# A change to a kernel

A Trainium2 kernel in raw Bass for eight cores. Each change is traced through the code before it is run; then its result is given, and at the end why.

## The inputs

From the reference program:

~~~python
kernel_name = 'mk_seq_preln_d1_jaxref_1024_644334'
def setup_inputs(seed: int = 0):
    np.random.seed(seed)
    _w = jnp.asarray
    def _L0_attn_setup():
        import jax, jax.numpy as jnp
        import numpy as np
        B, S, D = (4, 4096, 1024)
        key = jax.random.key(seed)
        ks = jax.random.split(key, 7)
        scale = 1.0 / np.sqrt(D)
        return {'x': jax.random.normal(ks[0], (B, S, D), dtype=jnp.float32), 'Wk': jax.random.normal(ks[1], (D, D), dtype=jnp.float32) * scale, 'bk': jax.random.normal(ks[2], (D,), dtype=jnp.float32) * scale, 'Wv': jax.random.normal(ks[3], (D, D), dtype=jnp.float32) * scale, 'bv': jax.random.normal(ks[4], (D,), dtype=jnp.float32) * scale, 'Wq': jax.random.normal(ks[5], (D, D), dtype=jnp.float32) * scale, 'bq': jax.random.normal(ks[6], (D,), dtype=jnp.float32) * scale}
    _L0_attn_in = _L0_attn_setup()
    def _L0_ffn_setup():
        import jax, jax.numpy as jnp
        import numpy as np
        MODEL_DIM = 1024
        HIDDEN = 2048
        NUM_GROUPS = 2
        EXPERTS_PER_GP = 4
        NUM_EXPERTS = NUM_GROUPS * EXPERTS_PER_GP
        TOP_K = 2
        B, T = (2, 2048)
        def _swiglu(x):
            a, b = jnp.split(x, 2, axis=-1)
            return jax.nn.silu(a) * b
        key = jax.random.key(seed)
        ks = jax.random.split(key, 7)
        s = 0.02
        return {'x': jax.random.normal(ks[0], (B, T, MODEL_DIM), jnp.float32), 'w_in': jax.random.normal(ks[1], (HIDDEN * 2, MODEL_DIM), jnp.float32) * s, 'w_out': jax.random.normal(ks[2], (MODEL_DIM, HIDDEN), jnp.float32) * s, 'w1': jax.random.normal(ks[3], (HIDDEN * 2, MODEL_DIM), jnp.float32) * s, 'w2': jax.random.normal(ks[4], (NUM_EXPERTS, MODEL_DIM, HIDDEN), jnp.float32) * s, 'wg': jax.random.normal(ks[5], (NUM_GROUPS, MODEL_DIM), jnp.float32) * s, 'we': jax.random.normal(ks[6], (NUM_EXPERTS, MODEL_DIM), jnp.float32) * s, 'gb': jnp.zeros((NUM_GROUPS,), jnp.float32), 'eb': jnp.zeros((NUM_EXPERTS,), jnp.float32)}
    _L0_ffn_in = _L0_ffn_setup()
    _d = {
        "L0_attn_x": _L0_attn_in["x"],
        "L0_attn_Wk": _L0_attn_in["Wk"],
        "L0_attn_bk": _L0_attn_in["bk"],
        "L0_attn_Wv": _L0_attn_in["Wv"],
        "L0_attn_bv": _L0_attn_in["bv"],
        "L0_attn_Wq": _L0_attn_in["Wq"],
        "L0_attn_bq": _L0_attn_in["bq"],
        "L0_ffn_w_in": _L0_ffn_in["w_in"],
        "L0_ffn_w_out": _L0_ffn_in["w_out"],
        "L0_ffn_w1": _L0_ffn_in["w1"],
        "L0_ffn_w2": _L0_ffn_in["w2"],
        "L0_ffn_wg": _L0_ffn_in["wg"],
        "L0_ffn_we": _L0_ffn_in["we"],
        "L0_ffn_gb": _L0_ffn_in["gb"],
        "L0_ffn_eb": _L0_ffn_in["eb"],
    }
    _x0 = _d["L0_attn_x"]
    _d["L0_attn_x"] = jax.random.normal(jax.random.fold_in(jax.random.key(seed), 1), (4, 8192, 1024), dtype=_x0.dtype)
    del _x0
    return _d
~~~

## The kernel

This version passes the check below. Parts that the changes do not touch are left out, as marked.

~~~python
import math
from collections import deque
from contextlib import ExitStack
import numpy as np
import ml_dtypes
import concourse.bass as bass
import concourse.mybir as mybir
from concourse.bass_utils import run_bass_kernel_spmd
F32 = mybir.dt.float32
BF16 = mybir.dt.bfloat16
I32 = mybir.dt.int32
ALU = mybir.AluOpType
ACTF = mybir.ActivationFunctionType
AX = mybir.AxisListType
BF = ml_dtypes.bfloat16
D = 1024
# ... lines 17 to 21 left out
C0 = 1.0 / 32.0
CLASSES = ((0, 1), (0, 2), (0, 3), (1, 3), (1, 2), (2, 3),
           (4, 5), (4, 6), (4, 7), (5, 7), (5, 6), (6, 7))
def _chunkmaj(a, p=128):
    R, C = a.shape
    return np.ascontiguousarray(
        a.reshape(R // p, p, C).transpose(1, 0, 2).reshape(p, (R // p) * C)
# ... lines 29 to 44 stand in the diff
    c = 1.0 / (N * math.sqrt(D))
    g[0, :] = c
    g[1:512, :] = math.sqrt(2.0) * np.cos(angn[1:512, :]) * c
    g[512, :] = alt[0:512] * c
    g[513:1024, :] = -math.sqrt(2.0) * np.sin(angn[1:512, :]) * c
    return {
        "ft": _chunkmaj(ft.astype(np.float32).astype(BF)),
        "gmat": _chunkmaj(g.astype(np.float32).astype(BF)),
        "ident": np.eye(128, dtype=np.float32),
        "ltri": np.triu(np.ones((128, 128), dtype=np.float32)),
# ... lines 55 to 58 left out
def build_nc(T=4096, TP=4096):
    assert T == 4096 and TP == 4096
    NT = T // 128
    NPT = TP // 128
    nc = bass.Bass("TRN2", target_bir_lowering=False)
    x_d = nc.dram_tensor("x", [T, D], F32, kind="ExternalInput")
    xp_d = nc.dram_tensor("xp", [TP, D], F32, kind="ExternalInput")
    mask_d = nc.dram_tensor("mask", [128, 1], F32, kind="ExternalInput")
    wk_d = nc.dram_tensor("Wk", [128, 8 * D], F32, kind="ExternalInput")
    wv_d = nc.dram_tensor("Wv", [128, 8 * D], F32, kind="ExternalInput")
    wq_d = nc.dram_tensor("Wq", [128, 8 * D], F32, kind="ExternalInput")
# ... lines 70 to 76 stand in the diff
    wia_d = nc.dram_tensor("w_inT_a", [16, 128, D], F32, kind="ExternalInput")
    wib_d = nc.dram_tensor("w_inT_b", [16, 128, D], F32, kind="ExternalInput")
    w1a_d = nc.dram_tensor("w1T_a", [16, 128, D], F32, kind="ExternalInput")
    w1b_d = nc.dram_tensor("w1T_b", [16, 128, D], F32, kind="ExternalInput")
    wo_d = nc.dram_tensor("w_outT", [128, 16 * D], F32, kind="ExternalInput")
    w2_d = nc.dram_tensor("w2T", [NE, 128, 16 * D], F32, kind="ExternalInput")
    wg_d = nc.dram_tensor("wgT", [128, 80], F32, kind="ExternalInput")
    gb_d = nc.dram_tensor("gbeb", [128, 10], F32, kind="ExternalInput")
    out_d = nc.dram_tensor("out", [T, D], F32, kind="ExternalOutput")
    x1s_d = nc.dram_tensor("x1s", [T, D], F32)
    hi_d = nc.dram_tensor("hi_s", [T, D], BF16)
    hs_d = nc.dram_tensor("hs_s", [NT, 128, 16, 128], BF16)
    y0_d = nc.dram_tensor("y0_s", [T, D], F32)
    rec_d = nc.dram_tensor("rec_s", [T, 16], F32)
    PE, DVE, ACT, SP, PL = nc.tensor, nc.vector, nc.scalar, nc.sync, nc.gpsimd
    with ExitStack() as glob:
        sem = lambda name: glob.enter_context(nc.semaphore(name))
        def at(name, kb, shape, dt):
            return nc.alloc_sbuf_tensor_at(name, shape, dt, offset=SB0 + int(kb * 1024))
        cofs = [204 * 1024]
        def cst(name, shape, dt):
            n = shape[1] * (2 if dt == BF16 else 4)
            o = cofs[0]
            cofs[0] += (n + 31) // 32 * 32
            assert SB0 + cofs[0] <= 229368
            return nc.alloc_sbuf_tensor_at(name, shape, dt, offset=SB0 + o)
        id_b = cst("id_b", [128, 128], BF16)
        lt_b = cst("lt_b", [128, 128], BF16)
        one_b = cst("one_b", [128, 128], BF16)
# ... lines 106 to 113 stand in the diff
        wg_b = cst("wg_b", [128, 80], BF16)
        gbb = cst("gbb", [128, 10], F32)
        stats = cst("stats", [128, 12], F32)
        aggr = cst("aggr", [128, 4], F32)
        rcol = cst("rcol", [128, 4], F32)
        nrm = cst("nrm", [128, 4], F32)
        qsc = cst("qsc", [128, 4], F32)
        st2 = cst("st2", [128, 12], F32)
        ag2 = cst("ag2", [128, 4], F32)
        rc2 = cst("rc2", [128, 4], F32)
        fl = cst("fl", [128, 8], I32)
        code = cst("code", [128, 4 * NT], I32)
        pos_i = cst("pos_i", [128, NT], I32)
        tok_i = cst("tok_i", [128, NT], I32)
        P = [glob.enter_context(nc.psum_tensor(f"P{i}", [128, D], F32)) for i in range(4)]
        hiT = at("hiT", 0, [128, 8 * T], BF16)
        hiT3 = hiT.ap().rearrange("p (dc n) -> p dc n", dc=8)
        s_cst = sem("s_cst")
        s_ini = sem("s_ini")
        CST = 128
        DVE.memset(one_b[:, :], 1.0)
        DVE.memset(eps_c[:, :], 1e-5)
        DVE.memset(negc[:, :], -C0)
        DVE.drain()
        DVE.engine_nop().then_inc(s_ini, 1)
        ACT.wait_ge(s_ini, 1)
# ... lines 140 to 146 stand in the diff
        sv_mt = sem("sv_mt")
        st_o = sem("st_o")
        sc_cc = sem("sc_cc")
        sx = [sem(f"sx{i}") for i in range(6)]
        cnt_sp = {0: 0, 1: 0, 2: 0, 3: 0}
        ld_need = {}
        ss = [sem(f"ss{i}") for i in range(2)]
        st_f = sem("st_f")
        sc_f = sem("sc_f")
# ... lines 156 to 158 left out
        sv_ln = sem("sv_ln")
# ... lines 160 to 169 left out
        st_m = sem("st_m")
        sc_m = sem("sc_m")
# ... lines 172 to 186 left out
        with ExitStack() as stA:
            wtk_b = at("wtk_b", 64, [128, 8 * D], BF16)
            wtv_b = at("wtv_b", 80, [128, 8 * D], BF16)
            wtq_b = at("wtq_b", 96, [128, 8 * D], BF16)
            ps_tr, ps_kv, ps_q, ps_id = P
            psA16 = ps_tr[:, 0:512].bitcast(BF16)
            psB16 = ps_tr[:, 512:1024].bitcast(BF16)
            xf = at("xf", 144, [128, 4 * D], F32)
            xln_b = at("xln_b", 160, [128, 2 * D], BF16)
# ... lines 196 to 275 stand in the diff
                PL.dma_start(wg_b[:, :], wg_d[:, :]).then_inc(s_cst, 16)
# ... lines 277 to 284 stand in the diff
                GTOT = NPT + NT
                def xsrc(g):
                    return xf[:, (g % 4) * D:(g % 4 + 1) * D]
                def sp_load(g):
                    if g >= 4:
                        SP.wait_ge(sv_td, g - 3)
                    ap = xp_t[g] if g < NPT else x_t[g - NPT]
# ... lines 292 to 295 left out
                def d_stats(g):
# ... lines 297 to 299 left out
                    DVE.drain()
                    DVE.bn_aggr(aggr[:, 2 * (g % 2):2 * (g % 2) + 2], stats[:, :])
                    DVE.drain()
                    DVE.engine_nop().then_inc(sv_st, 1)
                def a_lnexp(g):
                    r = g % 2
                    ACT.wait_ge(sv_st, g + 1)
                    if g >= 2:
                        ACT.wait_ge(sv_ln, g - 1)
                    ACT.activation(rcol[:, 2 * r + 1:2 * r + 2], aggr[:, 2 * r + 1:2 * r + 2],
                                   ACTF.Ln, bias=eps_c[:, 0:1])
                    ACT.drain()
                    ACT.activation(rcol[:, 2 * r:2 * r + 1], rcol[:, 2 * r + 1:2 * r + 2],
                                   ACTF.Exp, scale=-0.5)
                    ACT.drain()
                    ACT.activation(m2c[:, r:r + 1], aggr[:, 2 * r:2 * r + 1], ACTF.Identity,
                                   scale=rcol[:, 2 * r:2 * r + 1], bias=negc[:, 0:1])
                    ACT.drain()
                    ACT.nop().then_inc(sc_ln, 1)
                def d_apply(g):
                    r = g % 2
                    DVE.wait_ge(sc_ln, g + 1)
                    if g < NPT:
                        dst = xln_all[:, g * D:(g + 1) * D]
                    else:
                        t = g - NPT
                        if t >= 2:
                            DVE.wait_ge(st_xT, t - 1)
                        dst = xln_b[:, r * D:(r + 1) * D]
                    DVE.tensor_scalar(dst, xsrc(g), rcol[:, 2 * r:2 * r + 1], m2c[:, r:r + 1],
                                      ALU.mult, ALU.subtract)
                    DVE.drain()
                    DVE.engine_nop().then_inc(sv_ln, 1)
                    if g < NPT:
                        DVE.engine_nop().then_inc(sv_td, 1)
                def ln_chain(g):
# ... lines 336 to 361 stand in the diff
                    mi.then_inc(st_mt, 1)
                    DVE.wait_ge(st_mt, r + 1)
                    DVE.tensor_copy(
                        m_sb.ap().rearrange("p (q n) -> p q n", q=8)[:, r + 1:8, r * 128:(r + 1) * 128],
                        b[:, 0:(7 - r) * 128].rearrange("p (q n) -> p q n", n=128)).then_inc(sv_mt, 1)
                def p_trX(t):
                    PE.wait_ge(sv_ln, NPT + t + 1)
# ... lines 369 to 373 left out
                    for cc in range(8):
                        mi = PE.matmul(ps_kv[:, cc * 128:(cc + 1) * 128],
                                       xl[:, cc * 128:(cc + 1) * 128], id_b[:, :],
                                       start=True, stop=True)
                    mi.then_inc(st_xT, 1)
                def a_evacX(t):
# ... lines 380 to 382 left out
                    ACT.copy(xT_b[:, (t % 2) * D:(t % 2 + 1) * D], ps_kv[:, :]).then_inc(sc_xT, 1)
                def _pj(ps, xt, wt, dc, h):
                    return PE.matmul(ps[:, 512 * h:512 * (h + 1)],
# ... lines 386 to 388 left out
                def p_projK(t):
                    PE.wait_ge(sc_xT, t + 1)
                    xt = xT_b[:, (t % 2) * D:(t % 2 + 1) * D]
                    for dc in range(8):
                        for h in range(2):
                            mi = _pj(ps_kv, xt, wtk_b, dc, h)
                    mi.then_inc(st_k, 1)
                def p_projQ(t, h):
# ... lines 397 to 399 left out
                    for dc in range(8):
                        mi = _pj(ps_q, xt, wtq_b, dc, h)
                    if h == 1:
                        mi.then_inc(st_q, 1)
                def a_evacK(t):
# ... lines 405 to 407 left out
                    ACT.copy(kvs_b[:, 0:D], ps_kv[:, :]).then_inc(sc_k, 1)
                def p_projV(t):
                    if t == 0:
                        PE.wait_ge(sv_cr, 1)
                    elif t == 1:
                        PE.wait_ge(sc_v, 2)
                    elif t >= 2:
                        PE.wait_ge(sv_x1, t - 1)
                    xt = xT_b[:, (t % 2) * D:(t % 2 + 1) * D]
                    for h in range(2):
                        for dc in range(8):
                            mi = _pj(ps_id, xt, wtv_b, dc, h)
                        mi.then_inc(st_v, 1)
                def a_evacV(t):
                    for h in range(2):
# ... lines 423 to 429 stand in the diff
                    DVE.tensor_mul(t4, pa[:, 512:1024], pb[:, 0:512])
                    if half is not None:
                        DVE.wait_ge(*half)
# ... lines 433 to 442 stand in the diff
                    if t >= 2:
                        DVE.wait_ge(st_cm, t - 1)
                    cmul(kv_b[:, (t % 2) * D:(t % 2 + 1) * D],
                         kvs_b[:, 0:D], kvs_b[:, D:2 * D], (sc_v, 2 * t + 2))
                    DVE.engine_nop().then_inc(sv_kv, 1)
                def p_cum(t):
                    PE.wait_ge(sv_kv, t + 1)
# ... lines 450 to 457 left out
                    for h in range(2):
                        PE.matmul(ps_tr[:, 512 * h:512 * (h + 1)], e127[:, :],
                                  cqs_b[:, 512 * h:512 * (h + 1)], start=True, stop=False)
                        mi = PE.matmul(ps_tr[:, 512 * h:512 * (h + 1)], lt_b[:, :],
                                       kv[:, 512 * h:512 * (h + 1)], start=False, stop=True)
                    mi.then_inc(st_cm, 1)
                def a_evacCQ(t):
                    ACT.wait_ge(st_cm, t + 1)
                    ACT.wait_ge(st_q, t + 1)
                    if t >= 1:
                        ACT.wait_ge(sv_q1, t)
                    ACT.copy(cqs_b[:, 0:D], ps_tr[:, :]).then_inc(sc_cc, 1)
                    ACT.copy(cq2_b[:, :], ps_q[:, :]).then_inc(sc_cq, 1)
                def d_queried(t):
                    DVE.wait_ge(sc_cc, t + 1)
                    DVE.wait_ge(sc_cq, t + 1)
# ... lines 474 to 480 stand in the diff
                    if t >= 1:
                        ACT.wait_ge(sv_sc, t)
                    ACT.activation(sq_f[:, :], qd_b[:, :], ACTF.Square, accum_out=nrm[:, 0:1])
                    ACT.drain()
                    ACT.activation(nrm[:, 1:2], nrm[:, 0:1], ACTF.Ln)
                    ACT.drain()
                    ACT.activation(nrm[:, 2:3], nrm[:, 1:2], ACTF.Exp, scale=0.5)
                    ACT.drain()
                    ACT.nop().then_inc(sc_nm, 1)
                def d_qsc(t):
                    r = 2 * (t % 2)
                    DVE.wait_ge(sc_nm, t + 1)
                    DVE.tensor_scalar(nrm[:, 3:4], nrm[:, 2:3], 1e-9, None, ALU.add)
                    DVE.drain()
                    DVE.reciprocal(qsc[:, r:r + 1], nrm[:, 3:4])
                    DVE.drain()
                    DVE.tensor_scalar(qsc[:, r + 1:r + 2], qsc[:, r:r + 1], -1.0, None, ALU.mult)
                    DVE.drain()
                    DVE.engine_nop().then_inc(sv_sc, 1)
                def p_trQ(t):
                    PE.wait_ge(sv_q1, t + 1)
                    PE.wait_ge(sc_cq, t + 1)
                    for cc in range(8):
                        mi = PE.transpose(psA16[:, cc * 128:(cc + 1) * 128],
                                          qd_b[:, cc * 128:(cc + 1) * 128], id_b[:, :])
                    mi.then_inc(st_qT, 1)
                def a_evacQn(t):
# ... lines 508 to 510 left out
                    ACT.copy(qT_b[:, :], psA16).then_inc(sc_qT, 1)
                def p_idft(t):
# ... lines 513 to 519 left out
                    for h in range(2):
                        for i, fc in enumerate((0, 1, 4, 5)):
                            fc += 2 * h
                            mi = PE.matmul(ps_id[:, 512 * h:512 * (h + 1)],
# ... lines 524 to 526 left out
                    mi.then_inc(st_id, 1)
                def d_x1(t):
                    g = NPT + t
# ... lines 530 to 535 left out
                    ev = ps_id[:, 0:512].rearrange("p (o n) -> p o n", o=1).broadcast_to((128, 2, 512))
                    od = ps_id[:, 512:1024]
                    DVE.scalar_tensor_tensor(x1.rearrange("p (o n) -> p o n", o=2), ev,
                                             qsc[:, r:r + 1],
                                             xsrc(g).rearrange("p (o n) -> p o n", o=2),
                                             ALU.mult, ALU.add)
                    DVE.drain()
                    DVE.scalar_tensor_tensor(x1[:, 0:512], od, qsc[:, r:r + 1], x1[:, 0:512],
                                             ALU.mult, ALU.add)
                    DVE.scalar_tensor_tensor(x1[:, 512:1024], od, qsc[:, r + 1:r + 2],
                                             x1[:, 512:1024], ALU.mult, ALU.add)
                    DVE.drain()
# ... lines 548 to 552 left out
                a_lnexp(0)
                d_stats(1)
                ntile = [0]
                def ln_step():
                    pt = ntile[0]
                    ntile[0] += 1
                    sp_load(pt + 3)
                    d_apply(pt)
# ... lines 561 to 621 stand in the diff
                    if dc >= 2:
                        PE.wait_ge(sv_m, dc - 1)
                    for c8 in range(8):
                        for h in range(2):
                            mi = PE.matmul(psG[:, 512 * h:512 * (h + 1)],
                                           m_sb[:, c8 * D + dc * 128: c8 * D + (dc + 1) * 128],
                                           wtv_b[:, c8 * D + 512 * h: c8 * D + 512 * (h + 1)],
                                           start=(c8 == 0), stop=(c8 == 7))
                    mi.then_inc(st_o, 1)
# ... lines 631 to 636 left out
                    DVE.drain()
                    DVE.engine_nop().then_inc(sv_m, 1)
                def osum(dc):
                    PE.wait_ge(sv_m, dc + 1)
                    q = (dc % 2) * 2048
                    for j in range(4):
                        mi = PE.matmul(acc_ps[j], one_b[:, :], hh[:, q + j * 512:q + (j + 1) * 512],
                                       start=(dc == 0), stop=(dc == 7))
                    mi.then_inc(st_o, 1)
                diag(0)
                for dc in range(8):
                    if dc < 7:
                        diag(dc + 1)
                    osum(dc)
# ... lines 651 to 661 stand in the diff
                DVE.engine_nop().then_inc(sv_cr, 1)
            gm_b = at("gm_b", 112, [128, 8 * 512], BF16)
            PL.wait_ge(sc_f, 24)
            PL.dma_start(gm_b[:, :], gm_d[:, :]).then_inc(s_gm, 16)
            qd_b = at("qd_b", 128, [128, D], BF16)
            qT_b = at("qT_b", 132, [128, D], BF16)
            prod = at("prod", 134, [128, 4 * 512], BF16)
            kv_b = at("kv_b", 138, [128, 2 * D], BF16)
            kvs_b = at("kvs_b", 174, [128, 2 * D], BF16)
            x1_sb = at("x1_sb", 182, [128, 2 * D], F32)
            sq_f = at("sq_f", 168, [128, D], F32)
            hi_b = [at("hi0_b", 172, [128, D], BF16), at("hi1_b", 180, [128, D], BF16)]
            cq2_b = at("cq2_b", 178, [128, D], BF16)
            hi_t = hi_d.ap().rearrange("(n p) d -> n p d", p=128)
            def d_st2(t):
# ... lines 677 to 680 left out
                DVE.drain()
                DVE.bn_aggr(ag2[:, 2 * r:2 * r + 2], st2[:, :])
                DVE.drain()
                DVE.engine_nop().then_inc(sv_l2, 1)
            def a_ln2(t):
# ... lines 686 to 689 left out
                ACT.activation(rc2[:, 2 * r + 1:2 * r + 2], ag2[:, 2 * r + 1:2 * r + 2],
                               ACTF.Ln, bias=eps_c[:, 0:1])
                ACT.drain()
                ACT.activation(rc2[:, 2 * r:2 * r + 1], rc2[:, 2 * r + 1:2 * r + 2],
                               ACTF.Exp, scale=-0.5)
                ACT.drain()
                ACT.nop().then_inc(sc_l2, 1)
            def d_hi(t):
# ... lines 698 to 702 left out
                DVE.tensor_scalar(hi_b[r][:, :], x1_sb[:, r * D:(r + 1) * D],
                                  ag2[:, 2 * r:2 * r + 1], rc2[:, 2 * r:2 * r + 1],
                                  ALU.subtract, ALU.mult)
                DVE.drain()
                DVE.engine_nop().then_inc(sv_hi, 1)
            def p_trH(t, bank=psB16):
# ... lines 709 to 711 left out
                for cc in range(8):
                    mi = PE.transpose(bank[:, cc * 128:(cc + 1) * 128],
                                      hi_b[r][:, cc * 128:(cc + 1) * 128],
                                      id_b[:, :])
                mi.then_inc(st_hT, 1)
            def a_evacH(t, bank=psB16):
                ACT.wait_ge(st_hT, t + 1)
                ACT.copy(hiT3[:, :, t * 128:(t + 1) * 128],
                         bank.rearrange("p (dc n) -> p dc n", dc=8)).then_inc(sc_hT, 1)
# ... lines 721 to 733 left out
            for t in range(NT):
                g = NPT + t
# ... lines 736 to 816 left out
        gT = at("gT", 64, [128, 16 * 2048], BF16)
        wo_b = at("wo_b", 128, [128, 16 * D], BF16)
        x1r = at("x1r", 160, [128, 4 * D], F32)
        gat = at("gat", 176, [128, 3 * D], BF16)
        recs = at("recs", 182, [128, NT * 16], F32)
        wir = at("wir", 184, [128, 4 * 2 * D], BF16)
        WS = (4 * D, 6 * D, 0, 2 * D)
        sil = at("sil", 200, [128, 4 * 512], BF16)
        hst = [at(f"hst{i}", 64 + 16 * i, [128, NT * 256], BF16) for i in range(2)]
        wR = at("wR", 0, [128, 160 * 512], BF16)
        hsr = at("hsr", 64, [128, 4 * 2048], BF16)
        acc = at("acc", 160, [128, 4 * D], F32)
# ... lines 829 to 837 left out
        def bc(ap, k):
            return ap.broadcast_to((128, NT, k))
# ... lines 840 to 874 left out
        def dv(f, hand=False):
            def run():
                i = f()
                DVE.drain()
# ... lines 879 to 884 left out
        def build_routing():
            TT, TS, STT = DVE.tensor_tensor, DVE.tensor_scalar, DVE.scalar_tensor_tensor
            RX = AX.X
            def iota(pat, base, mult, n, dst):
                k = len(iotas)
                src = rtile(f"ii{k}", n, I32)
                iotas.append((pat, base, mult, n, src[:, :]))
                dv(lambda: DVE.tensor_copy(dst, src[:, :]))
# ... lines 893 to 902 left out
            def first():
                DVE.wait_ge(st_rt, 1)
                return TT(gl, P[2][:, 0:320].rearrange("p (t k) -> p t k", k=10),
                          gbb.ap().rearrange("p (o k) -> p o k", o=1).broadcast_to((128, NT, 10)),
                          ALU.add)
# ... lines 908 to 910 left out
            dv(lambda: TT(b3(gd, 2), gl[:, :, 0:2], bc(gmx, 2), ALU.subtract))
            dv(lambda: TS(pen[:, :, 0:1], sel1, -BIG, None, ALU.mult))
            dv(lambda: TS(pen[:, :, 1:2], sel1, 1.0, BIG, ALU.subtract, ALU.mult))
# ... lines 914 to 920 left out
            def exps():
# ... lines 922 to 924 left out
                ACT.drain()
                ACT.nop().then_inc(sc_rt, 1)
# ... lines 927 to 1006 left out
        def w_load(gi):
            s = gi % 4
            if gi >= 4:
                PL.wait_ge(st_s1, s1_end(gi - 4))
            hc = gi % 16
            pa, pb = (wia_d, wib_d) if gi < 32 else (w1a_d, w1b_d)
            PL.dma_start(wir[:, WS[s]: WS[s] + D], pa.ap()[hc]).then_inc(s_wi[s], 16)
            PL.dma_start(wir[:, WS[s] + D: WS[s] + 2 * D], pb.ap()[hc]).then_inc(s_wi[s], 16)
        def ab_step(gi, k, rhs, dst, first):
            s = gi % 4
            pa = P[0][:, (k % 2) * 512:(k % 2 + 1) * 512]
            pb = P[1][:, (k % 2) * 512:(k % 2 + 1) * 512]
# ... lines 1019 to 1025 left out
            for dc in range(8):
                mi = PE.matmul(pb, wir[:, WS[s] + D + dc * 128: WS[s] + D + (dc + 1) * 128],
                               rhs(dc), start=(dc == 0), stop=(dc == 7))
            mi.then_inc(st_s1, 1)
            sl = sil[:, (k % 4) * 512:(k % 4 + 1) * 512]
            ACT.wait_ge(st_s1, k + 1)
            ACT.activation(sl, pa, ACTF.Silu).then_inc(sc_sil, 1)
            DVE.wait_ge(sc_sil, k + 1)
            dst(sl, pb).then_inc(sv_g1, 1)
        def gates():
            PE.wait_ge(s_cst, CST)
            for t in range(NT):
                for dc in range(8):
                    mi = PE.matmul(P[2][:, 10 * t:10 * t + 10],
# ... lines 1040 to 1042 left out
            mi.then_inc(st_rt, 1)
# ... lines 1044 to 1050 left out
        def y_tile(m):
            ps = P[2 + m % 2]
# ... lines 1053 to 1061 left out
            for hc in range(16):
                for h in range(2):
                    mi = PE.matmul(ps[:, 512 * h:512 * (h + 1)],
# ... lines 1065 to 1067 left out
            mi.then_inc(st_y, 1)
# ... lines 1069 to 1082 left out
        def sorted_tr(t):
# ... lines 1084 to 1090 left out
            for cc in range(8):
                mi = PE.transpose(b[:, cc * 128:(cc + 1) * 128],
                                  gat[:, s * D + cc * 128: s * D + (cc + 1) * 128], id_b[:, :])
            mi.then_inc(st_sT, 1)
# ... lines 1095 to 1102 left out
        for pat, base, mult, n, dst in iotas:
            PL.iota(dst, pat, base=base, channel_multiplier=mult).then_inc(sp_io, 1)
# ... lines 1105 to 1219 left out
        for eng in (PE, DVE, PL):
            eng.wait_ge(sv_rt, RFIN)
# ... lines 1222 to 1234 left out
        def pe_visit(t, e):
# ... lines 1236 to 1239 left out
            PE.nop().then_inc(s_emp[j], -1)
            for hc in range(16):
                for h in range(2):
                    mi = PE.matmul(P[j][:, 512 * h:512 * (h + 1)],
# ... lines 1244 to 1246 left out
            mi.then_inc(s_ful[j], 1)
        def dve_visit(t, e):
# ... lines 1249 to 1255 left out
            DVE.drain()
# ... lines 1257 to 1297 left out
def kernel(L0_attn_x, L0_attn_Wk, L0_attn_bk, L0_attn_Wv, L0_attn_bv,
           L0_attn_Wq, L0_attn_bq, L0_ffn_w_in, L0_ffn_w_out, L0_ffn_w1,
           L0_ffn_w2, L0_ffn_wg, L0_ffn_we, L0_ffn_gb, L0_ffn_eb):
    Bsz, S, _ = L0_attn_x.shape
# ... lines 1302 to 1305 left out
        return np.ascontiguousarray(np.asarray(v, dtype=np.float32).reshape(8, 128).T)
# ... lines 1307 to 1333 left out
    for c in range(NCORES):
        bidx, half = c // 2, c % 2
# ... lines 1336 to 1343 left out
    for c in range(NCORES):
        bidx, half = c // 2, c % 2
# ... lines 1346 to 1348 left out
~~~

## The check

Each version is built for the chip and then run in the instruction-level simulator with its race detector on. The run must end, and the outputs must be finite and agree with the reference within bounds. A version can fail by a data race, a semaphore race, a deadlock, NaN or inf, wrong values, a read of memory that it has not written, or a refusal by the build. The simulator fills memory that was never written with NaN and refuses most reads of bytes that still belong to an earlier tile.

## Change 1, to the kernel above

~~~diff
--- before.py
+++ after.py
@@ -29,16 +29,18 @@
     )
 def _make_consts():
     N = D
-    j = np.arange(N, dtype=np.float64)
+    j = np.arange(512, dtype=np.float64)
     f = np.concatenate([np.arange(0, 512, 2), np.arange(1, 512, 2)]).astype(np.float64)
     ang = 2.0 * np.pi * np.outer(j, f) / N
     cosm = np.cos(ang)
     sinm = np.sin(ang)
     alt = np.where(np.arange(N) % 2 == 0, 1.0, -1.0)
-    ft = np.zeros((N, N), dtype=np.float64)
-    ft[:, 0:512] = cosm
-    ft[:, 512] = alt
-    ft[:, 513:1024] = -sinm[:, 1:512]
+    ft = np.zeros((512, N), dtype=np.float64)
+    ft[:, 0:256] = cosm[:, 0:256]
+    ft[:, 256:512] = -sinm[:, 0:256]
+    ft[:, 256] = alt[0:512]
+    ft[:, 512:768] = cosm[:, 256:512]
+    ft[:, 768:1024] = -sinm[:, 256:512]
     n_ = np.arange(512, dtype=np.float64)
     angn = 2.0 * np.pi * np.outer(f, n_) / N
     g = np.zeros((N, 512), dtype=np.float64)
@@ -70,7 +72,7 @@
     bk_d = nc.dram_tensor("bk", [128, 8], F32, kind="ExternalInput")
     bv_d = nc.dram_tensor("bv", [128, 8], F32, kind="ExternalInput")
     bq_d = nc.dram_tensor("bq", [128, 8], F32, kind="ExternalInput")
-    ft_d = nc.dram_tensor("ft", [128, 8 * D], BF16, kind="ExternalInput")
+    ft_d = nc.dram_tensor("ft", [128, 4 * D], BF16, kind="ExternalInput")
     gm_d = nc.dram_tensor("gmat", [128, 8 * 512], BF16, kind="ExternalInput")
     id_d = nc.dram_tensor("ident", [128, 128], F32, kind="ExternalInput")
     lt_d = nc.dram_tensor("ltri", [128, 128], F32, kind="ExternalInput")
@@ -106,8 +108,9 @@
         e127 = cst("e127", [128, 128], BF16)
         mask_f = cst("mask_f", [128, 1], F32)
         bcol = cst("bcol", [128, 24], F32)
+        bsd = cst("bsd", [128, 24], F32)
         wsum = cst("wsum", [128, 24], F32)
-        wadd = cst("wadd", [128, 24], F32)
+        vsd = cst("vsd", [128, 24], F32)
         m2c = cst("m2c", [128, 2], F32)
         negc = cst("negc", [128, 1], F32)
         eps_c = cst("eps_c", [128, 1], F32)
@@ -140,7 +143,8 @@
         PE.wait_ge(s_ini, 1)
         s_ft = sem("s_ft")
         s_gm = sem("s_gm")
-        s_w = [sem(f"s_w{i}") for i in range(4)]
+        s_w = [sem(f"s_w{i}") for i in range(3)]
+        sv_ge = sem("sv_ge")
         sc_w = sem("sc_w")
         sv_w = sem("sv_w")
         st_mt = sem("st_mt")
@@ -196,80 +200,84 @@
             xT_b = at("xT_b", 164, [128, 2 * D], BF16)
             cqs_b = at("cqs_b", 142, [128, D], BF16)
             with ExitStack() as stF:
-                ftb = at("ftb", 112, [128, 8 * D], BF16)
-                wch = at("wch", 128, [128, 4 * D], F32)
+                ftb = at("ftb", 112, [128, 4 * D], BF16)
+                wch = at("wch", 120, [128, 6 * D], F32)
                 wc_b = [at(f"wc{i}_b", 160 + 16 * i, [128, 8 * D], BF16) for i in range(2)]
                 m_sb = at("m_sb", 176, [128, 8 * D], BF16)
                 hh = at("hh", 168, [128, 2 * 4 * 512], BF16)
-                junk = at("junk", 192, [128, D], BF16)
+                junk = at("junk", 192, [128, 2 * D], BF16)
+                zero_b = at("zero_b", 200, [128, 512], BF16)
+                DVE.memset(zero_b[:, :], 0.0)
                 imp = at("imp", 192, [128, D], F32)
                 car = at("car", 196, [128, D], F32)
                 xln_all = at("xln_all", 0, [128, NPT * D], BF16)
                 w_ds = (wk_d, wv_d, wq_d)
                 wts = (wtk_b, wtv_b, wtq_b)
-                def w_load(j):
-                    if j >= 4:
-                        PL.wait_ge(sv_w, j - 3)
-                    PL.dma_start(wch[:, (j % 4) * D:(j % 4 + 1) * D],
-                                 w_ds[j // 8].ap()[:, (j % 8) * D:(j % 8 + 1) * D]
-                                 ).then_inc(s_w[j % 4], 16)
-                def w_sum(j):
-                    src = wch[:, (j % 4) * D:(j % 4 + 1) * D]
-                    ACT.wait_ge(s_w[j % 4], 16 * (j // 4 + 1))
-                    if j == 0:
-                        ACT.wait_ge(s_cst, CST)
-                        ACT.activation(bcol[:, :], bcol[:, :], ACTF.Identity, scale=1.0 / (D * C0))
-                    ACT.activation(junk[:, :], src, ACTF.Identity, accum_out=wsum[:, j:j + 1])
+                def wsrc(p, k):
+                    return wch[:, (p % 3 * 2 + k) * D:(p % 3 * 2 + k + 1) * D]
+                def w_load(p):
+                    if p >= 3:
+                        PL.wait_ge(sv_w, p - 2)
+                    w, jp = divmod(p, 4)
+                    for k in range(2):
+                        c = jp + 4 * k
+                        PL.dma_start(wsrc(p, k), w_ds[w].ap()[:, c * D:(c + 1) * D]
+                                     ).then_inc(s_w[p % 3], 16)
+                def w_sum(p):
+                    ACT.wait_ge(s_w[p % 3], 32 * (p // 3 + 1))
+                    for k in range(2):
+                        ai = ACT.activation(junk[:, k * D:(k + 1) * D], wsrc(p, k), ACTF.Identity, scale=-1.0 / D,
+                                            accum_out=wsum[:, 2 * p + k:2 * p + k + 1])
                     ACT.drain()
-                    ACT.activation(wadd[:, j:j + 1], wsum[:, j:j + 1], ACTF.Identity,
-                                   scale=-1.0 / D, bias=bcol[:, j:j + 1]).then_inc(sc_w, 1)
-                def w_add(j):
-                    src = wch[:, (j % 4) * D:(j % 4 + 1) * D]
-                    DVE.wait_ge(sc_w, j + 1)
-                    if j >= 16:
-                        DVE.wait_ge(st_f, 8 * (j // 8 - 1))
-                    DVE.tensor_scalar(wc_b[j // 8 % 2][:, (j % 8) * D:(j % 8 + 1) * D], src,
-                                      wadd[:, j:j + 1], None, ALU.add).then_inc(sv_w, 1)
-                def fold(g):
+                    ACT.nop().then_inc(sc_w, 1)
+                def w_add(p):
+                    w, jp = divmod(p, 4)
+                    DVE.wait_ge(sc_w, p + 1)
+                    if w >= 2:
+                        DVE.wait_ge(st_f, 8 * (w - 1))
+                    if p == 0:
+                        DVE.wait_ge(s_cst, CST)
+                        b4 = bcol.ap().rearrange("p (w k j) -> p w k j", w=3, k=2)
+                        DVE.tensor_scalar(bcol[:, :], bcol[:, :], 1.0 / (D * C0), None, ALU.mult)
+                        DVE.drain()
+                        d4 = bsd.ap().rearrange("p (k w j) -> p w k j", w=3, k=2)
+                        DVE.tensor_add(d4[:, :, 0, :], b4[:, :, 0, :], b4[:, :, 1, :])
+                        DVE.tensor_sub(d4[:, :, 1, :], b4[:, :, 0, :], b4[:, :, 1, :])
+                        DVE.drain()
+                    ops = (ALU.add, ALU.subtract)
+                    for k in range(2):
+                        DVE.scalar_tensor_tensor(
+                            vsd[:, 2 * p + k:2 * p + k + 1], wsum[:, 2 * p:2 * p + 1],
+                            wsum[:, 2 * p + 1:2 * p + 2], bsd[:, 12 * k + p:12 * k + p + 1],
+                            ops[k], ALU.add)
+                    DVE.drain()
+                    for k in range(2):
+                        di = DVE.scalar_tensor_tensor(
+                            wc_b[w % 2][:, (2 * jp + k) * D:(2 * jp + k + 1) * D], wsrc(p, 0),
+                            vsd[:, 2 * p + k:2 * p + k + 1], wsrc(p, 1), ALU.add, ops[k])
+                    di.then_inc(sv_w, 1)
+                def fold(g, ps):
                     w, dc = divmod(g, 8)
-                    ps = P[2 + g % 2]
                     if dc == 0:
-                        PE.wait_ge(sv_w, 8 * (w + 1))
-                    if g == 0:
-                        PE.wait_ge(s_ft, 32)
-                    if g >= 2:
-                        PE.wait_ge(sc_f, g - 1)
-                    for jc in range(8):
-                        for h in range(2):
+                        PE.wait_ge(sv_w, 4 * (w + 1))
+                    for h in range(2):
+                        for jp in range(4):
+                            o = (2 * jp + h) * D + dc * 128
                             mi = PE.matmul(
-                                ps[:, 512 * h:512 * (h + 1)],
-                                wc_b[w % 2][:, jc * D + dc * 128: jc * D + (dc + 1) * 128],
-                                ftb[:, jc * D + 512 * h: jc * D + 512 * (h + 1)],
-                                start=(jc == 0), stop=(jc == 7))
+                                ps[:, 512 * h:512 * (h + 1)], wc_b[w % 2][:, o:o + 128],
+                                ftb[:, jp * D + 512 * h: jp * D + 512 * (h + 1)],
+                                start=(jp == 0), stop=(jp == 3))
                     mi.then_inc(st_f, 1)
-                def fold_evac(g):
+                def fold_evac(g, ps):
                     w, dc = divmod(g, 8)
-                    ps = P[2 + g % 2]
                     ACT.wait_ge(st_f, g + 1)
-                    dst = wts[w][:, dc * D:(dc + 1) * D]
-                    if w == 0:
-                        d2 = dst.rearrange("p (a f) -> p a f", a=2)
-                        s2 = ps.ap().rearrange("p (a f) -> p a f", a=2)
-                        ACT.activation(d2[:, :, 1:512], s2[:, :, 1:512], ACTF.Identity,
-                                       scale=math.sqrt(2.0))
-                        ACT.activation(d2[:, :, 0:1], s2[:, :, 0:1], ACTF.Identity)
-                    elif w == 1:
-                        ACT.copy(dst, ps[:, :])
-                    else:
-                        ACT.activation(dst[:, 0:513], ps[:, 0:513], ACTF.Identity)
-                        ACT.activation(dst[:, 513:1024], ps[:, 513:1024], ACTF.Identity, scale=-1.0)
-                    ACT.drain()
-                    ACT.nop().then_inc(sc_f, 1)
-                for j in range(4):
-                    w_load(j)
-                for h in range(2):
-                    ACT.dma_start(ftb[:, 4 * h * D:4 * (h + 1) * D],
-                                  ft_d.ap()[:, 4 * h * D:4 * (h + 1) * D]).then_inc(s_ft, 16)
+                    dst = wts[w][:, dc * D:(dc + 1) * D].rearrange("p (r e k) -> p e r k", r=2, e=2)
+                    src = ps.ap().rearrange("p (e r k) -> p e r k", r=2, e=2)
+                    ACT.activation(dst, src, ACTF.Identity,
+                                   scale=math.sqrt(2.0) if w == 0 else 1.0).then_inc(sc_f, 1)
+                for p in range(3):
+                    w_load(p)
+                ACT.dma_start(ftb[:, :], ft_d[:, :]).then_inc(s_ft, 16)
                 PL.dma_start(id_b[:, :], id_d[:, :]).then_inc(s_cst, 16)
                 PL.dma_start(lt_b[:, :], lt_d[:, :]).then_inc(s_cst, 16)
                 PL.dma_start(mask_f[:, :], mask_d[:, :]).then_inc(s_cst, 16)
@@ -277,8 +285,8 @@
                 PL.dma_start(gbb[:, :], gb_d[:, :]).then_inc(s_cst, 16)
                 for i, b_d in enumerate((bk_d, bv_d, bq_d)):
                     PL.dma_start(bcol[:, 8 * i:8 * i + 8], b_d[:, :]).then_inc(s_cst, 16)
-                for j in range(4, 24):
-                    w_load(j)
+                for p in range(3, 12):
+                    w_load(p)
                 x_t = x_d.ap().rearrange("(n p) d -> n p d", p=128)
                 xp_t = xp_d.ap().rearrange("(n p) d -> n p d", p=128)
                 x1s_t = x1s_d.ap().rearrange("(n p) d -> n p d", p=128)
@@ -336,26 +344,30 @@
                     d_stats(g)
                     a_lnexp(g)
                     d_apply(g)
-                def gram(pt, r, ps):
-                    lo = r * 128
-                    for h in range(2):
-                        a = max(lo, 512 * h)
-                        if a >= 512 * (h + 1):
-                            continue
-                        o = 0 if r < 4 else 512
-                        mi = PE.matmul(ps[:, a - o:512 * (h + 1) - o],
-                                       xln_all[:, pt * D + lo:pt * D + lo + 128],
-                                       xln_all[:, pt * D + a:pt * D + 512 * (h + 1)],
-                                       start=(pt == 0), stop=(pt == NPT - 1))
+                BANK = [P[i // 2][:, (i % 2) * 512:(i % 2 + 1) * 512] for i in range(8)]
+                STREAM = ((0, 0, 512, 0, 0), (0, 512, 1024, 1, 0), (1, 128, 640, 2, 0),
+                          (1, 640, 1024, 3, 0), (2, 256, 768, 4, 0), (2, 768, 1024, 5, 0),
+                          (3, 384, 896, 6, 0), (3, 896, 1024, 3, 384), (4, 512, 1024, 7, 0),
+                          (6, 768, 1024, 5, 256))
+                REST = ((5, 640, 1024, 7, 0), (7, 896, 1024, 7, 384))
+                def gram(pt, parts):
+                    if pt == 0:
+                        for k in {p_[3] for p_ in parts if p_[4] > 0}:
+                            PE.matmul(BANK[k], id_b[:, :], zero_b[:, :], start=True, stop=False)
+                    for r, a, b, k, o in parts:
+                        two = any(p_[3] == k and p_[4] > 0 for p_ in parts)
+                        mi = PE.matmul(BANK[k][:, o:o + b - a],
+                                       xln_all[:, pt * D + r * 128:pt * D + r * 128 + 128],
+                                       xln_all[:, pt * D + a:pt * D + b],
+                                       start=(pt == 0 and not two),
+                                       stop=(pt == NPT - 1 and (o > 0 or not two)))
                     return mi
-                def gram_evac(r, ps):
-                    ACT.wait_ge(st_m, r + 1)
-                    o = 0 if r < 4 else 512
-                    ACT.copy(m_sb[:, r * D + r * 128:(r + 1) * D], ps[:, r * 128 - o:1024 - o]
-                             ).then_inc(sc_m, 1)
-                def gram_tr(r, bank):
-                    b = bank.bitcast(BF16)
-                    PE.wait_ge(sc_m, r + 1)
+                def gram_evac(eng, part):
+                    r, a, b, k, o = part
+                    f = ACT.copy if eng is ACT else DVE.tensor_copy
+                    return f(m_sb[:, r * D + a:r * D + b], BANK[k][:, o:o + b - a])
+                def gram_tr(r, k):
+                    b = BANK[k].bitcast(BF16)
                     for q in range(r + 1, 8):
                         mi = PE.transpose(b[:, (q - r - 1) * 128:(q - r) * 128],
                                           m_sb[:, r * D + q * 128:r * D + (q + 1) * 128], id_b[:, :])
@@ -423,7 +435,7 @@
                         ACT.wait_ge(st_v, 2 * t + h + 1)
                         ACT.copy(kvs_b[:, D + 512 * h:D + 512 * (h + 1)],
                                  ps_id[:, 512 * h:512 * (h + 1)]).then_inc(sc_v, 1)
-                def cmul(dst_ap, pa, pb, half=None):
+                def cmul(dst_ap, pa, pb, half=None, conj=False):
                     t1, t2 = prod[:, 0:512], prod[:, 512:1024]
                     t3, t4 = prod[:, 1024:1536], prod[:, 1536:2048]
                     DVE.tensor_mul(t1, pa[:, 0:512], pb[:, 0:512])
@@ -433,10 +445,16 @@
                     DVE.tensor_mul(t2, pa[:, 512:1024], pb[:, 512:1024])
                     DVE.tensor_mul(t3, pa[:, 0:512], pb[:, 512:1024])
                     DVE.drain()
-                    DVE.tensor_sub(dst_ap[:, 1:512], t1[:, 1:512], t2[:, 1:512])
-                    DVE.tensor_add(dst_ap[:, 513:1024], t3[:, 1:512], t4[:, 1:512])
-                    DVE.tensor_copy(dst_ap.rearrange("p (a n) -> p a n", a=2)[:, :, 0],
-                                    prod[:, 0:1024].rearrange("p (a n) -> p a n", a=2)[:, :, 0])
+                    d2 = dst_ap.rearrange("p (a n) -> p a n", a=2)[:, :, 0]
+                    r2 = prod[:, 0:1024].rearrange("p (a n) -> p a n", a=2)[:, :, 0]
+                    if conj:
+                        DVE.tensor_add(dst_ap[:, 1:512], t1[:, 1:512], t2[:, 1:512])
+                        DVE.tensor_sub(dst_ap[:, 513:1024], t4[:, 1:512], t3[:, 1:512])
+                        DVE.tensor_copy(d2, r2)
+                    else:
+                        DVE.tensor_sub(dst_ap[:, 1:512], t1[:, 1:512], t2[:, 1:512])
+                        DVE.tensor_add(dst_ap[:, 513:1024], t3[:, 1:512], t4[:, 1:512])
+                        DVE.tensor_scalar(d2, r2, math.sqrt(0.5), None, ALU.mult)
                     DVE.drain()
                 def d_products(t):
                     DVE.wait_ge(sc_v, 2 * t + 1)
@@ -474,7 +492,7 @@
                     if t >= 1:
                         DVE.wait_ge(sc_nm, t)
                         DVE.wait_ge(st_qT, t)
-                    cmul(qd_b[:, :], cqs_b[:, 0:D], cq2_b[:, :])
+                    cmul(qd_b[:, :], cqs_b[:, 0:D], cq2_b[:, :], conj=True)
                     DVE.engine_nop().then_inc(sv_q1, 1)
                 def a_norm(t):
                     ACT.wait_ge(sv_q1, t + 1)
@@ -561,61 +579,73 @@
                     d_stats(pt + 2)
                     a_lnexp(pt + 1)
                 PE.wait_ge(s_cst, CST)
+                PE.wait_ge(s_ft, 16)
+                for p in range(8):
+                    if p >= 4:
+                        fold_evac(2 * (p - 4), P[2 * (p - 4) % 4])
+                        fold_evac(2 * (p - 4) + 1, P[(2 * (p - 4) + 1) % 4])
+                    w_sum(p)
+                    ln_step()
+                    w_add(p)
+                    if p == 3:
+                        for g in range(8):
+                            if g >= 4:
+                                PE.wait_ge(sc_f, g - 3)
+                            fold(g, P[g % 4])
+                for g in range(8, 16):
+                    PE.wait_ge(sc_f, g - 3)
+                    fold(g, P[g % 4])
+                DVE.tensor_copy(e127[:, :], id_b[:, 127:128].broadcast_to((128, 128)))
+                qp = 8
+                while ntile[0] < NPT:
+                    if ntile[0] < 12:
+                        i = 2 * (ntile[0] - 8)
+                        fold_evac(8 + i, P[i % 4])
+                        fold_evac(9 + i, P[(i + 1) % 4])
+                    q = qp < 12 and ntile[0] >= 13 + 5 * (qp - 8)
+                    if q:
+                        w_sum(qp)
+                    ln_step()
+                    if q:
+                        w_add(qp)
+                        qp += 1
+                PE.wait_ge(sc_f, 16)
+                for pt in range(NPT):
+                    PE.wait_ge(sv_ln, pt + 1)
+                    mi = gram(pt, STREAM)
+                mi.then_inc(st_m, 1)
+                ACT.wait_ge(st_m, 1)
+                DVE.wait_ge(st_m, 1)
+                for i in (8, 0, 1, 6, 7):
+                    gram_evac(ACT, STREAM[i]).then_inc(sc_m, 1)
+                for i in (2, 3, 4, 5, 9):
+                    gram_evac(DVE, STREAM[i]).then_inc(sv_ge, 1)
+                a_lnexp(NPT + 1)
+                PE.wait_ge(sc_m, 1)
+                for pt in range(NPT):
+                    mi = gram(pt, REST)
+                mi.then_inc(st_m, 1)
+                ACT.wait_ge(st_m, 2)
+                for part in REST:
+                    gram_evac(ACT, part).then_inc(sc_m, 1)
+                PE.wait_ge(sc_m, 5)
+                PE.wait_ge(sv_ge, 5)
+                for r in range(4):
+                    gram_tr(r, r)
+                PE.wait_ge(sc_m, 7)
                 for i in range(8):
-                    w_sum(i)
-                    if i in (3, 5, 7):
-                        ln_step()
-                    w_add(i)
-                DVE.wait_ge(s_cst, CST)
-                DVE.tensor_copy(e127[:, :], id_b[:, 127:128].broadcast_to((128, 128)))
-                pt = 0
-                for g in range(24):
-                    ready = ntile[0]
-                    if g >= 1:
-                        fold_evac(g - 1)
-                    if g + 8 < 24:
-                        w_sum(g + 8)
-                    while ntile[0] < min(NPT, 3 + (g + 1) * 29 // 23):
-                        ln_step()
-                    if g + 8 < 24:
-                        w_add(g + 8)
-                    fold(g)
-                    while pt < ready:
-                        PE.wait_ge(sv_ln, pt + 1)
-                        m0 = gram(pt, 0, P[0])
-                        m1 = gram(pt, 1, P[1])
-                        pt += 1
-                fold_evac(23)
-                a_lnexp(NPT + 1)
-                m0.then_inc(st_m, 1)
-                m1.then_inc(st_m, 1)
+                    if i >= 2:
+                        PE.wait_ge(sc_f, 16 + i - 1)
+                    fold(16 + i, P[2 + i % 2])
+                    fold_evac(16 + i, P[2 + i % 2])
+                for r in range(4, 7):
+                    PE.wait_ge(sv_mt, r - 3)
+                    gram_tr(r, r - 4)
                 DVE.wait_ge(st_f, 24)
                 d_apply(NPT)
                 d_apply(NPT + 1)
-                gram_evac(0, P[0])
-                gram_evac(1, P[1])
+                acc_ps = (P[0][:, 0:512], P[0][:, 512:1024], P[3][:, 0:512], P[3][:, 512:1024])
                 PE.wait_ge(sc_f, 24)
-                def gram_row(r, ps):
-                    for pt in range(NPT):
-                        mi = gram(pt, r, ps)
-                    mi.then_inc(st_m, 1)
-                    gram_evac(r, ps)
-                gram_row(2, P[2])
-                gram_row(3, P[3])
-                gram_tr(0, P[0][:, 0:512])
-                gram_tr(1, P[0][:, 512:1024])
-                gram_row(4, P[1][:, 0:512])
-                gram_row(5, P[1][:, 512:1024])
-                gram_tr(2, P[2][:, 0:512])
-                gram_tr(3, P[3][:, 0:512])
-                gram_row(6, P[2][:, 512:1024])
-                gram_row(7, P[3][:, 512:1024])
-                PE.wait_ge(sv_mt, 2)
-                gram_tr(4, P[0][:, 0:512])
-                gram_tr(5, P[0][:, 512:1024])
-                gram_tr(6, P[1][:, 0:512])
-                acc_ps = (P[0][:, 0:512], P[0][:, 512:1024], P[3][:, 0:512], P[3][:, 512:1024])
-                PE.wait_ge(sc_m, 8)
                 PE.wait_ge(sv_mt, 7)
                 def diag(dc):
                     psG = P[1 + dc % 2]
@@ -651,11 +681,11 @@
                 ACT.wait_ge(st_o, 16)
                 ACT.copy(imp[:, 0:512], acc_ps[1])
                 ACT.copy(imp[:, 512:1024], acc_ps[3]).then_inc(sc_w, 1)
-                DVE.wait_ge(sc_w, 25)
+                DVE.wait_ge(sc_w, 13)
                 DVE.tensor_sub(car[:, 1:512], acc_ps[0][:, 1:512], imp[:, 1:512])
-                DVE.tensor_copy(car[:, 0:1], acc_ps[0][:, 0:1])
+                DVE.tensor_scalar(car[:, 0:1], acc_ps[0][:, 0:1], math.sqrt(0.5), None, ALU.mult)
                 DVE.tensor_add(car[:, 513:1024], acc_ps[2][:, 1:512], imp[:, 513:1024])
-                DVE.tensor_copy(car[:, 512:513], imp[:, 0:1])
+                DVE.tensor_scalar(car[:, 512:513], imp[:, 0:1], math.sqrt(0.5), None, ALU.mult)
                 DVE.drain()
                 DVE.tensor_scalar(cqs_b[:, 0:D], car[:, :], mask_f[:, 0:1], None, ALU.mult)
                 DVE.drain()
~~~

### Trace

1. Hunks in order.
- `_make_consts`: `ft` becomes [512,1024], columns even-cos, even-sin (col 256 = alt), odd-cos, odd-sin; `ft_d` 4*D.
- Constants: `bsd` added, `wadd` becomes `vsd`.
- Semaphores: three `s_w`, new `sv_ge`.
- `ftb` 112–120 KiB, `wch` 120–144, `junk` 192–196, `zero_b` 200–201; `w_load`/`w_sum`/`w_add` work on pairs p=0..11; `fold`/`fold_evac` take a PSUM tensor.
- Loads p=3..11.
- `BANK`, `STREAM`, `REST`; `gram_evac` on ACT or DVE; `gram_tr` loses its `sc_m` wait.
- `cmul`: `conj`, factor sqrt(0.5).
- Main schedule rewritten.
- `sc_w` 13; `car` columns 0 and 512 scaled.

2. Constants space, 32-byte rounded: 4×256 + 32 + 4×96 + 3×32 + 160 + 64 + 64 + 4×32 + 64 + 2×32 + 32 + 512 + 2×128 = 2880 B. `SB0` is left out. With the 16 KiB scratch as `SB0`, 16384+208896+2880 = 228160 ≤ 229368. Growth is 96 B.

3. Arithmetic. `bcol` index is 8w+4k+j, chunk c = jp+4k. `bsd` is written at 12k+4w+j and read at `12 * k + p` with p = 4w+jp: equal. `wsum` holds −mean. k=0: W0+W1−m0−m1+b0+b1; k=1: W0−W1−m0+m1+b0−b1. Row j+512 has the same cos, sin and alt for even f and the opposite sign for odd f, so h=0 takes the sum block (`2 * jp + h`) and h=1 the difference. PSUM `(e r k)` goes to `(r e k)`: real even, real odd, imaginary even, imaginary odd; alt lands at column 512 as before. K now carries sqrt2 in columns 0 and 512 too, undone by sqrt(0.5) in `cmul` and in `car`. Conjugate product: real t1+t2, imaginary t4−t3 = ai·br − ar·bi, which replaces the removed −1 on Q. The values agree.

4. Weight ring. p=0: `s_w[0]` ≥ 32, both DMAs. p=3 reuses slot 0, waits `sv_w` ≥ 1 (`w_add(0)`), ACT waits 64. p=11: slot 2, `sv_w` ≥ 9 (`w_add(8)`), ACT waits 128. ACT's reads precede `w_add` through `sc_w`. `s_cst`: id, lt, mask, wg, gbb and three biases = 8×16 = 128, all issued before `w_load(3)` blocks, so `w_add(0)` can pass. `DVE.drain()` separates `bcol`→`bsd`→`vsd`→use. The two `junk` halves are disjoint and drained per p. `sv_w` rides on the second of the two `scalar_tensor_tensor`; the DVE queue is strict FIFO, and the Trainium skill does not say more on completion of the first.

5. Overlaps. `wc_b[0]` rewrite (w=2) waits `st_f` ≥ 8. `m_sb` shares 176–192 with `wc_b[1]`, read by folds 8–15, which precede the `st_m` matmul on PE. `xln_b` (160) is written after `DVE.wait_ge(st_f, 24)`. `gm_b` over `ftb` waits `sc_f` 24. `cqs_b` (142–144) is written on DVE long after `w_add(11)`, with drains between. `zero_b` is memset on DVE, and PE's first read follows `sv_ln` ≥ 1, raised after a `DVE.drain()`. `e127` follows the `s_cst` wait in `w_add(0)`. All closed.

6. Folds. fold(0) waits `sv_w` 4. fold(4) into P[0] waits `sc_f` 1 = evac(0), issued on ACT at p=4. fold(8) waits `sc_f` 5 and `sv_w` 8. fold(15) into P[3] waits `sc_f` 12 = evac(11). Evacs 8..15 are issued at ntile 8..11 with `P[i % 4]`, equal to g%4. Pairs 8..11 run at ntile 13, 18, 23, 28, so `sv_w` reaches 12 and `sc_w` 12, plus the `imp` copy = 13. No wait points at a later instruction of a blocked engine; no cycle.

7. Gram accumulation. `PE.wait_ge(sc_f, 16)` frees all eight banks. Coverage: rows 0–4 and 6 in `STREAM`, rows 5 and 7 in `REST`, each from r·128 to 1024; widths ≤ 512. Bank 3 holds row 1 at 0:384 and row 3 at 384:512; bank 5 holds row 2 at 0:256 and row 6 at 256:512. For those banks one `start=True` matmul writes zeros over all 512 columns and sets the written bits, and both groups use `start=False`, so each adds onto zero. `REST` does the same in bank 7 after `sc_m` ≥ 1, the copy of `STREAM[8]`. Sums are right.

8. Gram evacuation. Both engines are released by the same event: `ACT.wait_ge(st_m, 1)`, `DVE.wait_ge(st_m, 1)`.
- ACT, `(8, 0, 1, 6, 7)`: banks 7, 0, 1, 6, and 3 (columns 384:512).
- DVE, `(2, 3, 4, 5, 9)`: banks 2, 3 (columns 0:384), 4, 5, 5.
Do the two engines meet in one bank? Bank 5 stays on DVE. Bank 3 is read by ACT for `STREAM[7]` and by DVE for `STREAM[3]`, all 128 partitions, so every quadrant. Is there an order? ACT has no wait on `sv_ge`, and DVE has no wait on `sc_m`; only PE waits on these (`sc_m` 1, 5, 7; `sv_ge` 5). `gram_evac` is printed whole and holds no wait. The Trainium skill, "PSUM — Partial Sum Buffer", states that two engines on one bank × quadrant collide, a ScalarE read with a VectorE read included, also at disjoint columns, and that guards go by bank. The pair is unordered on every schedule. In time it is DVE's second copy against ACT's fifth, so a real overlap is only possible, and the bytes are disjoint reads. Finding: an unguarded bank conflict on bank 3.

9. Transposes and last folds. `gram_tr(0..3)` write banks 0–3 after `sc_m` 5 and `sv_ge` 5, which cover rows 0–3 of `m_sb` and replace the removed wait. ACT meanwhile reads bank 7 only. `sc_m` 7 covers rows 4–7 and frees bank 7. fold(16) uses banks 4–5, fold(17) banks 6–7; i=2 waits `sc_f` 17 = evac(16); i=7 waits 22 = evac(21), last user of P[3]. `gram_tr(4)` in bank 0 waits `sv_mt` 1, `gram_tr(6)` in bank 2 waits 3. `diag` starts after `sc_f` 24 and `sv_mt` 7. `a_lnexp(33)` waits `sv_ln` 32, raised by `d_apply(31)` before DVE's `st_m` wait. Part of `diag` is left out.

10. Operands. The `fold_evac` patterns have three free dimensions with partitions in dim 0, fp32 PSUM in, bf16 SBUF out on ACT. The `scalar_tensor_tensor` inputs all start at partition 0 and are fp32. DVE's gram copies take one PSUM input. Nothing illegal.

11. Weighing. Values, counts, space and waits close. The one open fault is step 8: ACT and DVE read bank 3 with no semaphore between them. The doubt is whether the detector reports a read against a read at disjoint columns; if it does not, the version would pass. The forecast is a data race reported as a PSUM bank conflict on `BANK[3]` at the evacuation of `STREAM`.

Verdict before the run: it fails with a data race (chance of passing: 42 in 100).

### Result

The version failed with a data race.

~~~text
PsumBankConflict: PSUM bank conflict (core 0): Activation READ(P1) and the earlier DVE READ(P1) both use PSUM bank 3, partitions 0-31, and nothing orders them: the earlier instruction is DVE instruction #291 and engine Activation is only synchronized with DVE instructions through #284.
Prior Instruction I-1579 : DVE TensorCopy out=[dt.bfloat16@m_sb_88_set+1664:[[8192, 128], [1, 384]]] in=[dt.float32@P1_set+512:[[1024, 128], [1, 384]]]  update:S[sv_ge]++1
Current Instruction I-1577 : ACT TensorCopy out=[dt.bfloat16@m_sb_88_set+3968:[[8192, 128], [1, 128]]] in=[dt.float32@P1_set+896:[[1024, 128], [1, 128]]]  update:S[sc_m]++1
~~~

## Trying a fix

Step 8 found this fault. ACT I-1577 reads P1+896, 128 columns (`STREAM[7]`); DVE I-1579 reads P1+512, 384 columns (`STREAM[3]`), both in bank 3. One engine must own each bank, so part 7 moves to DVE and part 2 moves to ACT, preserving both counts.

~~~diff
--- before.py
+++ after.py
@@ -617,7 +617,7 @@
                 ACT.wait_ge(st_m, 1)
                 DVE.wait_ge(st_m, 1)
-                for i in (8, 0, 1, 6, 7):
+                for i in (8, 0, 1, 6, 2):
                     gram_evac(ACT, STREAM[i]).then_inc(sc_m, 1)
-                for i in (2, 3, 4, 5, 9):
+                for i in (3, 7, 4, 5, 9):
                     gram_evac(DVE, STREAM[i]).then_inc(sv_ge, 1)
                 a_lnexp(NPT + 1)
~~~

ACT then reads banks 7, 0, 1, 6, 2, and DVE reads banks 3, 3, 4, 5, 5, so no bank is shared. `STREAM[8]` stays first for `sc_m` 1, and the totals stay five and five, so PE's waits still cover every part. No space or new wait is added. The remaining risk is a fault hidden in the later transposes, folds, left-out lines of `diag`, or the new values. Chance of passing: 85 in 100.

The patched version passed the check.

The run confirms that this assignment closes the conflict with the PE counts unchanged; it was not run on a chip. It cures the fault: DVE alone reads bank 3, and neither engine gains a wait. ACT and DVE still evacuate side by side, five parts each. "One engine must own each bank" is too strong: a semaphore between the two readers would also do. The two edited lines were tested only together.

## Why change 1 failed

The rule that decides comes from the Trainium skill, "PSUM — Partial Sum Buffer": two engines must not use one bank and quadrant unordered, two reads of disjoint columns included. Before the change `gram_evac` ran on ACT alone, so its copies shared one queue. A chip would be harmed whenever the two copies overlap in time: the skill reports a collision error and wrong read data; not run on a chip.

The trace in hindsight. Step 8 decided it, by listing the bank of every copy per engine and then looking for a wait between the two. One claim of step 9 is false: of rows 4 to 7 of `m_sb`, `sc_m` 7 covers only rows 4, 5 and 7. Row 6 is `STREAM[9]`, copied on DVE, and the earlier `PE.wait_ge(sv_ge, 5)` covers it, so the order holds by another wait. The result settles the doubt of step 11: the detector reports a read against a read at disjoint columns of one bank. The patched version differs only in which engine copies `STREAM[7]` and `STREAM[2]`, with every count kept, so its pass bears out the conclusions of steps 2 to 7, 9 and 10 in the simulator. Step 2 rested on a guessed `SB0` and step 9 on left-out lines of `diag`; step 4 left completion of the first `scalar_tensor_tensor` open.

To carry over. When a change packs two results into one PSUM bank and splits evacuation between ScalarE and VectorE, list the bank of every copy per engine. A bank on both lists, in the same 32-partition quadrant, needs a semaphore between the engines or a single reader, even for reads of disjoint columns.
